# A change to a kernel

A Trainium2 kernel in raw Bass. Each change is traced through the code before it is run; then its result is given, and at the end why.

## The inputs

The reference program's inputs, by name, type and shape:

~~~text
L0_attn_hidden_states: float32 [8, 256, 256]
L0_attn_w_qkv: float32 [256, 768]
L0_attn_b_qkv: float32 [768]
L0_attn_w_proj: float32 [256, 256]
L0_attn_b_proj: float32 [256]
L0_ffn_router_w: float32 [256, 64]
L0_ffn_router_bias: float32 [64]
L0_ffn_wg: float32 [64, 256, 64]
L0_ffn_wu: float32 [64, 256, 64]
L0_ffn_wd: float32 [64, 64, 256]
L0_ffn_swg: float32 [2, 256, 256]
L0_ffn_swu: float32 [2, 256, 256]
L0_ffn_swd: float32 [2, 256, 256]
L1_attn_W_in: float32 [9248, 256]
L1_attn_conv_w: float32 [512, 1, 4]
L1_attn_conv_b: float32 [512]
L1_attn_A_log: float32 [32]
L1_attn_D_param: float32 [512]
L1_attn_dt_bias: float32 [32]
L1_attn_W_out: float32 [256, 512]
L1_ffn_W0: float32 [1024, 256]
L1_ffn_bias0: float32 [1024]
L1_ffn_W1: float32 [256, 1024]
L1_ffn_bias1: float32 [256]
~~~

## The kernel

This version passes the check below. Parts that the changes do not touch are left out, as marked.

~~~python
from contextlib import ExitStack
import concourse.bass as bass
from concourse import mybir
F32 = mybir.dt.float32
F32R = mybir.dt.float32r
BF16 = mybir.dt.bfloat16
F16 = mybir.dt.float16
ALU = mybir.AluOpType
ACT = mybir.ActivationFunctionType
AX = mybir.AxisListType
P = 128
D = 256
KD = D // P
B, S = 8, 256
NT = B * S // P
TOK = B * S
EPS = 1e-5
NH, HD = 16, 16
NE, FE, TOPK = 64, 64, 4
# ... lines 20 to 22 left out
BIG = 3.0e38
SH, SHD, SN = 32, 16, 128
DI = SH * SHD
NC = DI // P
CHUNK = 512
NCH = TOK // CHUNK
TPC = CHUNK // P
FH = 1024
NFH = FH // P
BANKS = (range(100, 150), range(150, 200))
KEPT = range(200, 240)
class Chip:
    def __init__(self, nc):
        self.nc, self.count = nc, 0
        self.bank, self.held, self.kept = 0, [[], []], 0
    def next_stage(self):
        self.bank = 1 - self.bank
        for sem in self.held[self.bank]:
# ... lines 41 to 46 left out
    def sem(self, name):
        self.count += 1
        held = self.held[self.bank]
        held.append(self.nc.alloc_semaphore(f"{name}_{self.count}", num=BANKS[self.bank][len(held)]))
        return held[-1]
# ... lines 52 to 54 left out
    def memory(self, ctx):
        def sb(name, shape, dt=F32):
            self.count += 1
            return ctx.enter_context(self.nc.sbuf_tensor(f"{name}_{self.count}", shape, dt))
        def pb(name, shape):
            self.count += 1
            return ctx.enter_context(self.nc.psum_tensor(f"{name}_{self.count}", shape, F32))
# ... lines 62 to 69 left out
def repeat(eng, times, body):
    body(0)
    with eng.Fori(1, times) as i:
        body(i)
# ... lines 74 to 76 left out
def flat(ap):
    return ap.rearrange("p a b -> p (a b)")
# ... lines 79 to 81 left out
def stage_norm(chip, x, y, xh, xl, ident, add_y, make_norm, half=False, out=None, rows=None, fill=None):
# ... lines 83 to 85 left out
        sb, pb = chip.memory(ctx)
# ... lines 87 to 90 left out
        xn = sb("xn", [P, 2, 2, D])
# ... lines 92 to 95 left out
        var_ready = chip.sem("var_ready")
# ... lines 97 to 103 left out
            xn_ready = chip.sem("xn_ready")
            xn_turned = chip.sem("xn_turned")
# ... lines 106 to 110 left out
        def tiles(g):
            return slice(g * NORM_TILES, (g + 1) * NORM_TILES)
# ... lines 113 to 171 left out
                def scaled(dst, src, norm, t):
                    return nc.scalar.activation(dst, src, ACT.Identity, bias=shift[:, norm, t:t + 1],
                                                scale=rstd[:, norm, t:t + 1])
# ... lines 175 to 227 left out
SHIFT = ALIBI + PARTS
STACK = SHIFT + PARTS
VW = 2 * HD
# ... lines 231 to 239 left out
        sb, pb = chip.memory(ctx)
# ... lines 241 to 244 left out
        xn = sb("xn", [P, 2, 2, D])
        wraw = sb("wraw", [P, KD, 3 * D])
# ... lines 247 to 252 left out
        rest = sb("rest", [P, 2, CHUNK])
# ... lines 254 to 259 left out
        var_ready, rstd_ready = chip.sem("var_ready"), chip.sem("rstd_ready")
        ident_in = chip.sem("ident_in")
        xn_ready, xn_turned = chip.sem("xn_ready"), chip.sem("xn_turned")
        hi_ready, lo_ready = chip.sem("hi_ready"), chip.sem("lo_ready")
        loaded, raw_loaded, split_done = chip.sem("loaded"), chip.sem("raw_loaded"), chip.sem("split_done")
# ... lines 265 to 269 left out
        def tiles(g):
            return slice(g * FRONT, (g + 1) * FRONT)
# ... lines 272 to 356 left out
                def values(t):
                    if t >= 2:
                        pe.wait_ge(v_out, t - 1)
                    terms = [(a, w, k) for k in range(KD) for a, w in ((xh, wh), (xh, wl), (xl, wh))]
                    for m, (a, w, k) in enumerate(terms):
                        last = nc.tensor.matmul(pv[t % 2][:], a[:, k, t * P:(t + 1) * P], w[:, k, 2 * D:],
                                                start=(m == 0), stop=(m == len(terms) - 1))
                    last.then_inc(v_done, 1)
# ... lines 365 to 436 left out
                def split(n):
                    high, mid, _ = (parts[:, n % PARTBUFS, m, :] for m in split_order(n))
                    dve.wait_ge(qk_whole, n + 1)
                    if n >= 2:
                        dve.wait_ge(qk_parts, n - 1)
                    nc.vector.tensor_tensor(rest[:, n % 2, :], whole[:, n % 2, :], high, ALU.subtract
                                            ).then_inc(qk_rest, 1)
                    dve.wait_ge(qk_rest, n + 1)
                    nc.vector.tensor_copy(mid, rest[:, n % 2, :]).then_inc(qk_mid, 1)
# ... lines 446 to 477 left out
HALF = NH // 2
UNITS = 2 * B
QUADS = 4
HEADS = [2 * g + odd for odd in range(2) for g in range(QUADS)]
ROOM = 6
# ... lines 483 to 485 left out
S_BANKS, T_BANKS = 2, 3
LAG_PV, AT_TURN, AT_NORM, AT_PROJ, AT_ADD = 2, 0, 3, 5, 6
def load_stack(sp, qk_dram, stack, in_loaded, u):
    seq, k = u // 2, u % 2
    for side in range(2):
        src = qk_dram[side, k, :, :, seq * S:(seq + 1) * S]
# ... lines 492 to 500 left out
        sb, pb = chip.memory(ctx)
        wproj, bproj, identb, mask = (consts[n] for n in ("wproj", "bproj", "identb", "causal_add"))
# ... lines 503 to 516 left out
        loaded, in_loaded = consts["loaded"], consts["in_loaded"]
# ... lines 518 to 598 left out
                def values(n):
                    u, odd = n // HALF, n % HALF // QUADS
                    seq, k = u // 2, u % 2
                    pe.wait_ge(exped, n + 1)
                    if not odd and u >= 2:
                        pe.wait_ge(normed, u - 1)
                    for m, (lo, col) in enumerate(((0, 0), (P, S))):
                        for side in range(2):
                            for g in range(QUADS):
                                h = k * HALF + 2 * g + odd
                                left_side = (vpad[:, 2 * seq + m, h * VW:(h + 1) * VW], ones[:, odd, :])[side]
                                last = nc.tensor.matmul(
                                    po[u % 2][g * VW:(g + 1) * VW, side, lo:S], left_side,
                                    probT[:, (n - QUADS + 1 + g) % HELD, col:col + S - lo],
                                    start=(not odd and m == 0 and side == 0), stop=(odd == 1 and m == 1),
                                    skip_group_check=True)
                    last.then_inc(pv_done, 1)
# ... lines 616 to 715 left out
QUAD = 4
NQ = SLOT_TILES // QUAD
COPIES = 3 * QUAD
DEEP = 3
WEXP = D + P
# ... lines 721 to 724 left out
        sb, _ = chip.memory(room)
        xh, xl = (sb(name, [P, KD, TOK], F32R) for name in ("xh", "xl"))
        rows = sb("rows", [P, NT, D])
        stage_norm(chip, x, y, xh, xl, ident, True, True, rows=rows, fill=fill)
        stage_route(chip, rows, xh, xl, y, ident, xs, xs_clear, t, ins)
    with ExitStack() as room:
        sb, _ = chip.memory(room)
        weights = sb("weights", [P, NE, WEXP])
        stage_slots(chip, ident, xs, ys, weights, t, ins)
def stage_route(chip, rows, xh, xl, y, ident, xs, xs_clear, t, ins):
    nc = chip.nc
    chip.next_stage()
    TB = 8
    HALF = TB * NE
# ... lines 739 to 741 left out
    with ExitStack() as ctx:
        sb, pb = chip.memory(ctx)
        wraw = sb("wraw", [P, KD, NE])
        wh = sb("wh", [P, KD, NE], F32R)
        wl = sb("wl", [P, KD, NE], F32R)
        bias = sb("bias", [P, NE])
        sums = sb("sums", [P, 2, P], BF16)
# ... lines 749 to 759 left out
        total = sb("total", [P, NT])
# ... lines 761 to 766 left out
        before = sb("before", [P, NE])
# ... lines 768 to 782 left out
        loaded, chain = chip.sem("loaded"), chip.sem("router_chain")
# ... lines 784 to 788 left out
        s_loaded, none_set = chip.sem("s_loaded"), chip.sem("none_set")
# ... lines 790 to 793 left out
        with nc.Block() as block:
# ... lines 795 to 863 left out
                def body(c):
                    first = isinstance(c, int)
                    for s in range(SHARED):
                        pe.wait_ge(s_split, s + 1)
                        if not (first and s < 2):
                            pe.wait_ge(silu_done, c * SHARED + (s - 1))
                        hidden(pg[s % 2], s, 0, c, gate_done)
                        after(pe, prod_done, c * SHARED + s)
                        hidden(pu, s, D, c, up_done)
                        if s:
                            down(c, s - 1)
                        elif not first:
                            down(c - 1, SHARED - 1)
# ... lines 877 to 900 left out
            def _(dve):
# ... lines 902 to 909 left out
                for n in range(NT // TB):
                    half = slice(n * TB, (n + 1) * TB)
# ... lines 912 to 938 left out
                for n in range(2):
                    half = slice(n * TB, (n + 1) * TB)
# ... lines 941 to 990 left out
def stage_slots(chip, ident, xs, ys, weights, t, ins):
# ... lines 992 to 994 left out
    with ExitStack() as ctx:
        sb, pb = chip.memory(ctx)
# ... lines 997 to 1004 left out
        py = [[pb(f"py{n}{k}", [P, QUAD, P]) for k in range(KD)] for n in range(2)]
        w_loaded = [chip.sem("w_loaded") for _ in range(NE // QUAD)]
        x_loaded = [chip.sem("x_loaded") for _ in range(DEEP)]
# ... lines 1008 to 1015 left out
        with nc.Block() as block:
# ... lines 1017 to 1104 left out
            def _(act):
# ... lines 1106 to 1111 left out
                for g in range(NQ + 1):
# ... lines 1113 to 1119 left out
                    if g >= 1:
# ... lines 1121 to 1123 left out
                        nc.scalar.activation(yg[:, (g - 1) % 2, :, 0:P], py[(g - 1) % 2][0][:],
                                             ACT.Copy).then_inc(y_out[0], 1)
            @block.vector
            def _(dve):
# ... lines 1128 to 1133 left out
                for g in range(NQ + 1):
# ... lines 1135 to 1144 left out
                    if g >= 1:
# ... lines 1146 to 1148 left out
                        nc.vector.tensor_copy(yg[:, (g - 1) % 2, :, P:D], py[(g - 1) % 2][1][:]).then_inc(y_out[1], 1)
TAPS = 4
# ... lines 1151 to 1154 left out
MID_KINDS = 2
OF_Y, OF_X = range(MID_KINDS)
def stage_mid(chip, x, y, xh, xl, ys, moe, t, ident, ins):
# ... lines 1158 to 1160 left out
    val = t["val"].rearrange("p v (t n) -> p v t n", n=P)
    with ExitStack() as ctx:
        sb, pb = chip.memory(ctx)
        back = sb("back", [P, BACK, TOPK, D])
        stats = sb("stats", [P, MID_KINDS, NT, 6])
# ... lines 1166 to 1172 stand in the diff
        tri = sb("tri", [P, 2, P])
        chan = sb("chan", [P, NC, TAPS + 1])
        dt_bias = sb("dt_bias", [SH, 1])
        rate = sb("rate", [P, SH])
        pad = sb("pad", [P, NC, CHUNK // S, TAPS - 1 + S])
        conv = sb("conv", [P, NC, CHUNK // S, S])
        valT = sb("valT", [P, 2, CHUNK])
        gate = sb("gate", [P, 2, CHUNK])
        z = sb("z", [SH, TOK])
# ... lines 1182 to 1193 left out
        var_ready, rstd_ready = chip.sem("var_ready"), chip.sem("rstd_ready")
        y_scaled, xn_ready, xn_turned = chip.sem("y_scaled"), chip.sem("xn_ready"), chip.sem("xn_turned")
        hi_ready, lo_ready = chip.sem("hi_ready"), chip.sem("lo_ready")
        loaded, raw_loaded, split_done = chip.sem("loaded"), chip.sem("raw_loaded"), chip.sem("split_done")
        padded, proj_done, taken = chip.sem("padded"), chip.sem("proj_done"), chip.sem("taken")
        conv_link, silu_done = chip.sem("conv_link"), chip.sem("silu_done")
        val_turned, val_out = chip.sem("val_turned"), chip.sem("val_out")
        val_stored = [chip.sem("val_stored") for _ in range(2)]
# ... lines 1202 to 1208 stand in the diff
            return slice(g * TPC, (g + 1) * TPC)
        def convolved(c, v):
            return c * CONVS + (v // 2 + 1) * 2 * (TAPS - 1) - 1 + v % 2
        with nc.Block() as block:
            @block.sync
            def _(sp):
                sp.dma_start(wraw[:], ins["w_in"]).then_inc(raw_loaded, 16)
                for dst, src in ((tri, "tri"), (chan, "chan"), (dt_bias, "dt_bias"), (rate, "rate_log")):
                    sp.dma_start(dst[:], ins[src]).then_inc(loaded, 16)
                def body(c):
                    for v in range(NC):
                        sp.wait_ge(taken, c * CB_IN + (2 * v + 2))
                        sp.dma_start(t["gate"][v, :, bass.ts(c, CHUNK)], gate[:, v % 2, :]
                                     ).then_inc(gate_stored[v % 2], 16)
                    for v in range(NC):
# ... lines 1224 to 1230 stand in the diff
                    sp.wait_ge(val_stored[n], NCH * NC // 2 * 16)
                    sp.wait_ge(gate_stored[n], NCH * NC // 2 * 16)
                sp.wait_ge(cum_stored, 16)
            @block.gpsimd
            def _(pool):
# ... lines 1236 to 1245 left out
                def deviations(kind, g):
                    pool.wait_ge(var_ready, MID_KINDS * g + kind + 1)
                    link(nc.gpsimd.tensor_tensor(rstd[:, kind, tiles(g)], var[:, kind, tiles(g)], power[:], ALU.pow))
                    nc.gpsimd.tensor_tensor(shift[:, kind, tiles(g)], negmean[:, kind, tiles(g)],
                                            rstd[:, kind, tiles(g)], ALU.mult).then_inc(rstd_ready, 1)
# ... lines 1251 to 1253 left out
                nc.gpsimd.memset(pad[:, :, :, 0:TAPS - 1], 0.0).then_inc(padded, 1)
                for g in range(NCH):
                    near = [i for i in range((g + 1) * TPC, (g + 2) * TPC) if i < NT]
                    first = (1, 1, 2, 0)[g]
# ... lines 1258 to 1262 left out
                    deviations(OF_X, g)
                    for i in near[first + 1:]:
                        fetch(i)
            @block.tensor
            def _(pe):
                def turn(c):
                    for i in range(2):
                        pe.wait_ge(xn_ready, c * 2 + (i + 1))
                        after(pe, lo_ready, c * 2)
# ... lines 1272 to 1278 stand in the diff
                    pe.wait_ge(lo_ready, c * 2 + 2)
                    for n, blk in enumerate(BLOCKS):
# ... lines 1281 to 1284 left out
                        for m, (w, a, k) in enumerate(parts):
# ... lines 1286 to 1289 left out
                def values(c, some):
                    for v in some:
                        pe.wait_ge(silu_done, c * NC + (v + 1))
                        if v >= 2:
                            pe.wait_ge(val_out, c * NC + (v - 1))
                        else:
                            after(pe, val_out, c * NC)
                        for n in range(TPC):
                            last = nc.tensor.transpose(pv[v % 2][:, n * P:(n + 1) * P],
                                                       valT[:, v % 2, n * P:(n + 1) * P], ident[:])
                        last.then_inc(val_turned, 1)
                def body(c):
                    project(c)
                    values(c, (0, 1))
                    turn(c + 1)
# ... lines 1305 to 1311 stand in the diff
                for n in range(NT):
                    last = nc.tensor.transpose(pt[:, n, :], z[:, n * P:(n + 1) * P], ident[0:SH, 0:SH])
# ... lines 1314 to 1318 left out
                pe.wait_ge(val_out, NCH * NC)
                for n in range(NT):
                    last = nc.tensor.matmul(pcT[n // TPC][:, (n % TPC) * P:(n % TPC + 1) * P], ld_tok[:, n, :],
# ... lines 1322 to 1325 left out
            def _(act):
                def scaled(dst, src, kind, i):
                    return nc.scalar.activation(dst, src, ACT.Identity, bias=shift[:, kind, i:i + 1],
                                                scale=rstd[:, kind, i:i + 1])
                def scale_y(g):
                    act.wait_ge(rstd_ready, MID_KINDS * g + OF_Y + 1)
                    for i in range(g * TPC, (g + 1) * TPC):
                        last = scaled(y[:, i, :], y[:, i, :], OF_Y, i)
                    last.then_inc(y_scaled, 1)
# ... lines 1335 to 1344 stand in the diff
                        nc.scalar.activation(xh[:, :, b * S:(b + 1) * S], turned[b % 2][:],
                                             ACT.Copy).then_inc(hi_ready, 1)
                def take(c, some):
                    for n in some:
                        blk = BLOCKS[n]
                        act.wait_ge(proj_done, c * CB_IN + n + 1)
                        src = pin[n % 3]
                        halves = src[:].rearrange("p (b s) -> p b s", s=S)
                        if blk < NC:
                            if c:
                                act.wait_ge(silu_done, (c - 1) * NC + blk + 1)
                            nc.scalar.activation(pad[:, blk, :, TAPS - 1:], halves, ACT.Copy)
                            last = nc.scalar.activation(conv[:, blk, :, :], halves, ACT.Identity,
                                                        bias=chan[:, blk, TAPS:TAPS + 1],
# ... lines 1359 to 1365 left out
                        else:
                            last = nc.scalar.activation(z[:, c * CHUNK:(c + 1) * CHUNK], src[0:SH, :], ACT.Identity,
                                                        bias=dt_bias[:, 0:1])
                        last.then_inc(taken, 1)
                def silu(c, v):
                    use = c * NC // 2 + v // 2
                    act.wait_ge(conv_link, convolved(c, v))
                    if use:
                        act.wait_ge(val_stored[v % 2], use * 16)
                        act.wait_ge(val_turned, c * NC + v - 1)
                    nc.scalar.activation(valT[:, v % 2, :], conv[:, v, :, :].rearrange("p b s -> p (b s)"),
                                         ACT.Silu).then_inc(silu_done, 1)
                def values(c, v):
                    act.wait_ge(val_turned, c * NC + v + 1)
                    nc.scalar.activation(val[:, v, c * TPC:(c + 1) * TPC, :],
                                         pv[v % 2][:].rearrange("p (t n) -> p t n", n=P), ACT.Copy).then_inc(val_out, 1)
                act.wait_ge(loaded, CONSTS * 16)
                act.wait_ge(padded, 1)
# ... lines 1384 to 1412 left out
            def _(dve):
# ... lines 1414 to 1426 left out
                def statistics(src, kind, g):
# ... lines 1428 to 1432 left out
                    both, diff, m2, sq, total = (small[:, i, :] for i in range(5))
# ... lines 1434 to 1451 left out
                def convolve(c, first):
                    n = c * CONVS + first * (TAPS - 1)
                    dve.wait_ge(taken, c * CB_IN + BLOCKS.index(first + 1) + 1)
                    for k in range(TAPS - 2, -1, -1):
                        for v in (first, first + 1):
                            if k < TAPS - 2:
                                dve.wait_ge(conv_link, n - 1)
                            dst = conv[:, v, :, :]
                            nc.vector.scalar_tensor_tensor(dst, pad[:, v, :, k:k + S], chan[:, v, k:k + 1], dst,
                                                           ALU.mult, ALU.add).then_inc(conv_link, 1)
                            n += 1
                dve.wait_ge(raw_loaded, 16)
                nc.vector.tensor_copy(flat(wh[:]), flat(wraw[:])).then_inc(split_done, 1)
# ... lines 1465 to 1467 left out
                dve.wait_ge(loaded, CONSTS * 16)
# ... lines 1469 to 1490 left out
                nc.vector.tensor_scalar(t["negcum"][:], pcum, -1.0, None, ALU.mult)
                nc.vector.tensor_copy(t["rest"][:], prest)
                for c in range(1, NCH, 2):
                    dve.wait_ge(sums_done, c + 2)
                    nc.vector.tensor_copy(cum[:, c * CHUNK:(c + 1) * CHUNK], pcT[c]).then_inc(cum_out, 1)
def stage_ssm(chip, x, xh, xl, y, ys, moe, ident, ins):
    with ExitStack() as outer:
        sb, _ = chip.memory(outer)
        t = {
            "val": sb("val", [P, NC, TOK]),
            "negcum": sb("negcum", [P, NT, SH]),
            "rest": sb("rest", [P, B, SH]),
# ... lines 1503 to 1511 stand in the diff
ORDER = [2 * g + odd for odd in range(2) for g in range(GROUPS)]
# ... lines 1513 to 1522 stand in the diff
    val = t["val"].rearrange("p v (t n) -> p v t n", n=P)
    out = t["val"]
    padded = y.rearrange("p t d -> p (t d)").rearrange("p (h t n) -> p h t n", h=PER, n=2 * SHD)
    WCOL = 2 * KD * P
    with ExitStack() as ctx:
        sb, pb = chip.memory(ctx)
# ... lines 1529 to 1548 stand in the diff
        gate_loaded = [chip.sem("gate_loaded") for _ in range(2)]
# ... lines 1550 to 1560 stand in the diff
                def weights(i):
# ... lines 1562 to 1567 stand in the diff
                    b, c = m // NCH, m % NCH
                    if m >= 2:
                        sp.wait_ge(z_out, m - 1)
                    cols = slice(c * CHUNK, (c + 1) * CHUNK)
                    sp.dma_start(gate[:, m % 2, :], t["gate"][b, :, cols]).then_inc(gate_loaded[m % 2], 16)
# ... lines 1573 to 1599 stand in the diff
                    if b:
                        pool.wait_ge(c_done, (b - 1) * BLK_STEPS + (NCH - 1) * PER + j + 1)
                    nc.gpsimd.tensor_tensor(wh[:, j, :], wraw[:, i % 2, :], none[:].broadcast_to([P, WCOL]),
                                            ALU.add).then_inc(w_half, 1)
                    pool.wait_ge(w_half, i + 1)
                    nc.gpsimd.tensor_tensor(wl[:, j, :], wraw[:, i % 2, :], wh[:, j, :].bitcast(F32),
                                            ALU.subtract).then_inc(w_split, 1)
                def values(b, j):
                    h = ORDER[j]
# ... lines 1609 to 1626 stand in the diff
                    for m, (w, a, k) in enumerate(parts):
                        col = (what * KD + k) * P
                        last = nc.tensor.matmul(bank[:], w[:, j, col:col + P], a[:, k, c * CHUNK:(c + 1) * CHUNK],
                                                start=(m == 0), stop=(m == len(parts) - 1))
                    last.then_inc(done, 1)
                def products(n):
                    pe.wait_ge(b_out, n + 1)
# ... lines 1634 to 1667 stand in the diff
                            pe.wait_ge(b_out, n)
                        project(pbT, n, 0, b_done)
                        if n >= 1:
                            pe.wait_ge(c_out, n)
                        project(pcT, n, 1, c_done)
                    if 1 <= n <= HEAD_STEPS:
                        products(n - 1)
                    if n >= 2 and (n - 2) % GROUPS == GROUPS - 1:
# ... lines 1676 to 1719 stand in the diff
                    dve.wait_ge(y_done, 2 * m + 2)
                    dve.wait_ge(gate_loaded[m % 2], (m // 2 + 1) * 32)
                    nc.vector.scalar_tensor_tensor(direct[:, m % 2, :], direct[:, m % 2, :], skip[:, b:b + 1],
                                                   py[m % 2][:], ALU.mult, ALU.add).then_inc(z_half, 1)
# ... lines 1724 to 1740 stand in the diff
                take(HEAD_STEPS // PER - 1)
BACK_KINDS = 3
LN_Y, LN_X, LN_END = range(BACK_KINDS)
def stage_back(chip, t, x, y, xh, ident, ins):
    nc = chip.nc
    chip.next_stage()
    zT = t["val"]
    WCOL = 2 * D
    DEEP_HID = 4
    PAIRS_C = TPC // 2
    with ExitStack() as ctx:
        sb, pb = chip.memory(ctx)
        wout = sb("wout", [P, NC, D])
        wraw = sb("wraw", [P, NFH, WCOL])
# ... lines 1755 to 1766 left out
        xn = sb("xn", [P, 2, 2, D])
# ... lines 1768 to 1771 left out
        out_loaded, loaded = chip.sem("out_loaded"), chip.sem("loaded")
# ... lines 1773 to 1776 left out
        var_ready, rstd_ready = chip.sem("var_ready"), chip.sem("rstd_ready")
        y_scaled, end_scaled = chip.sem("y_scaled"), chip.sem("end_scaled")
        xn_rounded, xn_ready, xn_turned, hi_ready = (chip.sem(n) for n in ("xn_rounded", "xn_ready", "xn_turned",
# ... lines 1780 to 1789 left out
        def tiles(g):
            return slice(g * TPC, (g + 1) * TPC)
        with nc.Block() as block:
# ... lines 1793 to 1876 left out
            def _(act):
# ... lines 1878 to 1880 left out
                def scaled(dst, src, kind, i):
                    return nc.scalar.activation(dst, src, ACT.Identity, bias=shift[:, kind, i:i + 1],
                                                scale=rstd[:, kind, i:i + 1])
# ... lines 1884 to 1899 left out
                def gelu(g, n):
# ... lines 1901 to 1904 left out
                    nc.scalar.activation(act16[:, n % 2, :], ph[n % 2][:], ACT.Gelu,
                                         bias=bias0[:, n:n + 1]).then_inc(gelu_done, 1)
# ... lines 1907 to 1940 left out
            def _(dve):
                link = linker(dve, chain)
                def statistics(src, kind, g):
# ... lines 1944 to 1948 left out
                    both, diff, m2, sq, total = (small[:, i, :] for i in range(5))
# ... lines 1950 to 2002 left out
def program(nc, io):
    with ExitStack() as mem:
        chip = Chip(nc)
        x = mem.enter_context(nc.sbuf_tensor("x", [P, NT, D], F32))
        y = mem.enter_context(nc.sbuf_tensor("y", [P, NT, D], F32))
        ident = mem.enter_context(nc.sbuf_tensor("ident", [P, P], F32))
# ... lines 2009 to 2011 left out
        sb, _ = chip.memory(mem)
# ... lines 2013 to 2022 left out
        with ExitStack() as att:
# ... lines 2024 to 2032 left out
                "loaded": chip.kept_sem("att_loaded"),
            }
            qk_dram = nc.dram_tensor("qk_parts", (2, KD, len(PAIRS), P, TOK), BF16).ap()
            with ExitStack() as first:
                sb, _ = chip.memory(first)
                xh, xl = (sb(name, [P, KD, TOK], F32R) for name in ("xh", "xl"))
# ... lines 2039 to 2042 left out
        sb, _ = chip.memory(mem)
        xh, xl = (sb(name, [P, KD, TOK], F32R) for name in ("xh", "xl"))
# ... lines 2045 to 2054 left out
    w, bias = a["L0_attn_w_qkv"], a["L0_attn_b_qkv"]
# ... lines 2056 to 2087 left out
    sums = np.ones((P, 2, P), np.float32)
    sums[:, 0] = ~low & ~np.eye(P, dtype=bool)
    out["sums"] = sums.astype(np.dtype("bfloat16"))
    first = np.arange(NE, dtype=np.float32) * P
# ... lines 2092 to 2106 left out
    masked = np.where(low.T, 0.0, -BIG)
# ... lines 2108 to 2131 left out
~~~

## The check

Each version is built for the chip and then run in the instruction-level simulator with its race detector on. The run must end, and the outputs must be finite and agree with the reference within bounds. A version can fail by a data race, a semaphore race, a deadlock, NaN or inf, wrong values, a read of memory that it has not written, or a refusal by the build. The simulator fills memory that was never written with NaN and refuses most reads of bytes that still belong to an earlier tile.

## Change 1, to the kernel above

~~~diff
--- before.py
+++ after.py
@@ -1166,7 +1166,6 @@
         small = sb("small", [P, 5, TPC])
         power = sb("power", [P, TPC])
         negmean, var, rstd, shift = (sb(n, [P, MID_KINDS, NT]) for n in ("negmean", "var", "rstd", "shift"))
-        xn = sb("xn", [P, 2, 2, D])
         wraw = sb("wraw", [P, KD, CB_IN * P])
         wh = sb("wh", [P, KD, CB_IN * P], F32R)
         wl = sb("wl", [P, KD, CB_IN * P], F32R)
@@ -1202,7 +1201,7 @@
         gate_stored = [chip.sem("gate_stored") for _ in range(2)]
         act_link, soft_done, ld_done = chip.sem("act_link"), chip.sem("soft_done"), chip.sem("ld_done")
         z_turned, sums_done = chip.sem("z_turned"), chip.sem("sums_done")
-        cum_out, cum_stored = chip.sem("cum_out"), chip.sem("cum_stored")
+        cum_out, cum_stored, x_stored = chip.sem("cum_out"), chip.sem("cum_stored"), chip.sem("x_stored")
         CONSTS = 4
         CONVS = NC * (TAPS - 1)
         def tiles(g):
@@ -1224,7 +1223,11 @@
                         sp.wait_ge(silu_done, c * NC + (v + 1))
                         sp.dma_start(t["valT"][v, :, bass.ts(c, CHUNK)], valT[:, v % 2, :]
                                      ).then_inc(val_stored[v % 2], 16)
-                repeat(sp, NCH, body)
+                for c in range(NCH):
+                    sp.wait_ge(var_ready, MID_KINDS * c + OF_X + 1)
+                    sp.dma_start(t["x"][:, tiles(c), :], x[:, tiles(c), :]).then_inc(x_stored, 16)
+                    body(c)
+                sp.wait_ge(x_stored, NCH * 16)
                 sp.wait_ge(cum_out, NCH)
                 sp.dma_start(t["cum"], cum[:]).then_inc(cum_stored, 16)
                 for n in range(2):
@@ -1272,7 +1275,7 @@
                         for n in range(2):
                             for k in range(KD):
                                 last = nc.tensor.transpose(turned[i][:, k, n * P:(n + 1) * P],
-                                                           xn[:, i, n, k * P:(k + 1) * P], ident[:])
+                                                           y[:, c * TPC + 2 * i + n, k * P:(k + 1) * P], ident[:])
                         last.then_inc(xn_turned, 1)
                 parts = [(w, a, k) for k in range(KD) for w, a in ((wh, xh), (wh, xl), (wl, xh))]
                 def project(c):
@@ -1305,7 +1308,8 @@
                     values(c, (2, 3))
                 pe.wait_ge(split_done, 2)
                 turn(0)
-                repeat(pe, NCH - 1, body)
+                for c in range(NCH - 1):
+                    body(c)
                 project(NCH - 1)
                 values(NCH - 1, range(NC))
                 pe.wait_ge(taken, NCH * CB_IN)
@@ -1335,10 +1339,8 @@
                 def normal(g):
                     act.wait_ge(rstd_ready, MID_KINDS * g + OF_X + 1)
                     for b in range(2 * g, 2 * g + 2):
-                        if b >= 2:
-                            act.wait_ge(xn_turned, b - 1)
-                        scaled(xn[:, b % 2, 0, :], x[:, 2 * b, :], OF_X, 2 * b)
-                        scaled(xn[:, b % 2, 1, :], x[:, 2 * b + 1, :], OF_X, 2 * b + 1).then_inc(xn_ready, 1)
+                        scaled(y[:, 2 * b, :], x[:, 2 * b, :], OF_X, 2 * b)
+                        scaled(y[:, 2 * b + 1, :], x[:, 2 * b + 1, :], OF_X, 2 * b + 1).then_inc(xn_ready, 1)
                 def high_part(g):
                     for b in range(2 * g, 2 * g + 2):
                         act.wait_ge(xn_turned, b + 1)
@@ -1503,9 +1505,10 @@
             "cum": chip.nc.dram_tensor("ssm_cum", (SH, TOK), F32).ap(),
             "gate": chip.nc.dram_tensor("ssm_gate", (NC, P, TOK), F32).ap(),
             "valT": chip.nc.dram_tensor("ssm_val", (NC, P, TOK), F32).ap(),
+            "x": chip.nc.dram_tensor("ssm_x", (P, NT, D), F32).ap(),
         }
         stage_mid(chip, x, y, xh, xl, ys, moe, t, ident, ins)
-        stage_ssm_heads(chip, xh, xl, y, t, ins)
+        stage_ssm_heads(chip, x, xh, xl, y, t, ins)
         stage_back(chip, t, x, y, xh, ident, ins)
 GROUPS = 4
 PER = 2 * GROUPS
@@ -1513,10 +1516,11 @@
 BLK_STEPS = NCH * PER
 HEAD_STEPS = NC * BLK_STEPS
 BPC = CHUNK // S
-REACH = S + P
-KEEP = 2 * GROUPS
-CUMS = 6
-def stage_ssm_heads(chip, xh, xl, y, t, ins):
+KEEP = GROUPS + 2
+CUMS = 5
+EARLY = SH // 2
+NEXT_W = PER - 2
+def stage_ssm_heads(chip, x, xh, xl, y, t, ins):
     nc = chip.nc
     chip.next_stage()
     negcum, rest = t["negcum"], t["rest"]
@@ -1529,20 +1533,27 @@
         wraw = sb("wraw", [P, 2, WCOL])
         wh = sb("wh", [P, PER, WCOL], F32R)
         wl = sb("wl", [P, PER, WCOL], F32R)
-        mask = sb("mask", [P, S])
+        mask = sb("mask", [P, P])
         skip = sb("skip", [P, NC])
         bT = sb("bT", [P, 2, CHUNK])
         cT = sb("cT", [P, 2, CHUNK])
         cumrow = sb("cumrow", [P, CUMS, CHUNK])
-        masked = sb("masked", [P, 2, BPC, REACH])
-        decay = sb("decay", [P, 2, BPC, REACH])
-        mixT = sb("mixT", [P, KEEP, BPC, REACH])
+        masked = sb("masked", [P, 2, CHUNK])
+        decay = sb("decay", [P, 2, CHUNK])
+        grown = sb("grown", [P, 2, BPC, P])
+        cS = sb("cS", [P, KEEP, BPC, P])
+        mixT = sb("mixT", [P, KEEP, CHUNK])
         gate = sb("gate", [P, 2, CHUNK])
         direct = sb("direct", [P, 2, CHUNK])
+        late = sb("late", [P, SH - EARLY, KD * P])
+        pick = sb("pick", [P, 2, 2 * SHD])
         none = sb("none", [P, 1])
+        early = x.rearrange("p t d -> p (t d)").rearrange("p (h c) -> p h c", c=KD * P)
         pbT, pcT = pb("pbT", [P, CHUNK]), pb("pcT", [P, CHUNK])
-        pcb = [[pb(f"pcb{n}{q}", [P, REACH]) for q in range(BPC)] for n in range(2)]
+        pcb = [pb(f"pcb{n}", [P, CHUNK]) for n in range(2)]
         py = [pb(f"py{n}", [P, CHUNK]) for n in range(2)]
+        pstate = pb("pstate", [P, B * SHD])
+        psum = pcb + py
         loaded = chip.sem("loaded")
         w_loaded = [chip.sem("w_loaded") for _ in range(2)]
         cum_loaded = [chip.sem("cum_loaded") for _ in range(CUMS)]
@@ -1550,11 +1561,23 @@
         w_half, w_split = chip.sem("w_half"), chip.sem("w_split")
         b_done, c_done = chip.sem("b_done"), chip.sem("c_done")
         b_out, c_out, dec_masked, dec_out = (chip.sem(n) for n in ("b_out", "c_out", "dec_masked", "dec_out"))
+        grown_out, c_scaled = chip.sem("grown_out"), chip.sem("c_scaled")
         cb_done, mix_out = chip.sem("cb_done"), chip.sem("mix_out")
         y_done, z_half, z_out = chip.sem("y_done"), chip.sem("z_half"), chip.sem("z_out")
         v_ready, none_set, zeros_set = chip.sem("v_ready"), chip.sem("none_set"), chip.sem("zeros_set")
+        rest_out, decayed, summed = chip.sem("rest_out"), chip.sem("decayed"), chip.sem("summed")
+        sums_out = [chip.sem("sums_out") for _ in range(KD)]
+        state_done, state_out, x_loaded = chip.sem("state_done"), chip.sem("state_out"), chip.sem("x_loaded")
+        pick_set = chip.sem("pick_set")
         def place(n):
             return n // BLK_STEPS, n // PER % NCH, n % PER
+        def sums(head):
+            return early[:, head, :] if head < EARLY else late[:, head - EARLY, :]
+        def states_at(n):
+            if n < PER:
+                return n
+            b, j = (n + NEXT_W) // BLK_STEPS, (n + NEXT_W) % BLK_STEPS
+            return b * PER + j if 0 < b < NC and j < PER else None
         with nc.Block() as block:
             @block.sync
             def _(sp):
@@ -1562,6 +1585,7 @@
                     b, j = i // PER, i % PER
                     if i >= 2:
                         sp.wait_ge(w_split, i - 1)
+                        sp.wait_ge(state_done, i - 1)
                     sp.dma_start(wraw[:, i % 2, :], ins["w_bc"][b * PER + ORDER[j], :, :]
                                  ).then_inc(w_loaded[i % 2], 16)
                 def streams(m):
@@ -1573,27 +1597,33 @@
                     sp.dma_start(direct[:, m % 2, :], t["valT"][b, :, cols]).then_inc(gate_loaded[m % 2], 16)
                 for i in range(2):
                     weights(i)
-                for dst, src in ((mask, "mask_turned"), (skip, "skip")):
-                    sp.dma_start(dst[:], ins[src]).then_inc(loaded, 16)
+                sp.dma_start(mask[:], ins["mask_turned"][:, 0:P]).then_inc(loaded, 16)
+                sp.dma_start(skip[:], ins["skip"]).then_inc(loaded, 16)
                 for n in range(HEAD_STEPS):
                     b, c, j = place(n)
                     if n >= CUMS:
                         sp.wait_ge(dec_masked, n - CUMS + 1)
+                        sp.wait_ge(grown_out, n - CUMS + 1)
                     row = t["cum"][b * PER + ORDER[j]:b * PER + ORDER[j] + 1, c * CHUNK:(c + 1) * CHUNK]
                     sp.dma_start(cumrow[:, n % CUMS, :], row.broadcast_to([P, CHUNK])
                                  ).then_inc(cum_loaded[n % CUMS], 16)
-                    if n < PER - 2:
-                        weights(n + 2)
-                    if c == NCH - 1 and b + 1 < NC:
-                        weights((b + 1) * PER + j)
+                    i = n + 2 if n < PER - 2 else states_at(n + 2)
+                    if i is not None and i >= 2:
+                        weights(i)
                     if j == 2:
                         streams(n // PER)
+                    if n == EARLY // PER * BLK_STEPS + PER:
+                        sp.wait_ge(y_done, EARLY // PER * NCH * 2)
+                        sp.dma_start(x[:], t["x"]).then_inc(x_loaded, 16)
+                sp.wait_ge(x_loaded, 16)
             @block.gpsimd
             def _(pool):
                 chip.clear_old()
                 nc.gpsimd.memset(none[:], 0.0).then_inc(none_set, 1)
-                nc.gpsimd.memset(padded, 0.0).then_inc(zeros_set, 1)
-                pool.wait_ge(none_set, 1)
+                nc.gpsimd.memset(pick[:], 0.0).then_inc(none_set, 1)
+                pool.wait_ge(none_set, 2)
+                for odd in range(2):
+                    nc.gpsimd.memset(pick[:, odd, odd * SHD:(odd + 1) * SHD], 1.0).then_inc(pick_set, 1)
                 def split(b, j):
                     i = b * PER + j
                     pool.wait_ge(w_loaded[i % 2], (i // 2 + 1) * 16)
@@ -1609,18 +1639,48 @@
                     at = h % 2 * SHD
                     nc.gpsimd.tensor_copy(padded[:, j, :, at:at + SHD], val[:, b, :, h * SHD:(h + 1) * SHD]
                                           ).then_inc(v_ready, 1)
-                for b in range(NC):
+                for j in range(2):
+                    split(0, j)
+                pool.wait_ge(summed, KD * B)
+                nc.gpsimd.memset(padded, 0.0).then_inc(zeros_set, 1)
+                for j in range(2, GROUPS):
+                    split(0, j)
+                pool.wait_ge(zeros_set, 1)
+                for j in range(GROUPS):
+                    values(0, j)
+                for j in range(GROUPS, PER):
+                    split(0, j)
+                for j in range(GROUPS, PER):
+                    values(0, j)
+                for b in range(1, NC):
                     for j in range(PER):
                         split(b, j)
                     for half in range(2):
-                        if b == 0:
-                            pool.wait_ge(zeros_set, 1)
-                        else:
-                            pool.wait_ge(y_done, (b - 1) * 2 * NCH + 2 * (NCH - 1) + half + 1)
+                        pool.wait_ge(y_done, (b - 1) * 2 * NCH + 2 * (NCH - 1) + half + 1)
                         for j in range(half * GROUPS, (half + 1) * GROUPS):
                             values(b, j)
             @block.tensor
             def _(pe):
+                def total(q, k):
+                    n = q * KD + k
+                    pe.wait_ge(decayed, q + 1)
+                    if n >= len(psum):
+                        pe.wait_ge(sums_out[k], (n - len(psum)) // KD + 1)
+                    nc.tensor.matmul(psum[n % len(psum)][:], y[:, 2 * q, k * P:(k + 1) * P],
+                                     mixT[:, q % KEEP, :], start=True, stop=True).then_inc(summed, 1)
+                def states(i):
+                    b, j = i // PER, i % PER
+                    pe.wait_ge(w_loaded[i % 2], (i // 2 + 1) * 16)
+                    if i == 0:
+                        for k in range(KD):
+                            pe.wait_ge(sums_out[k], B)
+                    else:
+                        pe.wait_ge(state_out, i)
+                    for k in range(KD):
+                        last = nc.tensor.matmul(pstate[:], wraw[:, i % 2, k * P:(k + 1) * P],
+                                                sums(b * PER + ORDER[j])[:, k * P:(k + 1) * P],
+                                                start=(k == 0), stop=(k == KD - 1))
+                    last.then_inc(state_done, 1)
                 def project(bank, n, what, done):
                     _, c, j = place(n)
                     parts = [(w, a, k) for k in range(KD) for w, a in ((wh, xh), (wh, xl), (wl, xh))]
@@ -1634,34 +1694,45 @@
                     pe.wait_ge(c_out, n + 1)
                     if n >= 2:
                         pe.wait_ge(mix_out, n - 1)
-                    for q in range(BPC):
-                        o = q * S
-                        nc.tensor.matmul(pcb[n % 2][q][:, 0:S], bT[:, n % 2, o:o + P], cT[:, n % 2, o:o + S],
-                                         start=True, stop=True)
-                        last = nc.tensor.matmul(pcb[n % 2][q][:, S:REACH], bT[:, n % 2, o + P:o + S],
-                                                cT[:, n % 2, o + P:o + S], start=True, stop=True)
+                    for i in range(TPC):
+                        o = slice(i * P, (i + 1) * P)
+                        last = nc.tensor.matmul(pcb[n % 2][:, o], bT[:, n % 2, o], cT[:, n % 2, o],
+                                                start=True, stop=True)
                     last.then_inc(cb_done, 1)
                 def outputs(n):
                     b, c, j = place(n)
                     chunk, odd = n // PER, j // GROUPS
                     pe.wait_ge(mix_out, n + 1)
+                    pe.wait_ge(c_scaled, n + 1)
                     pe.wait_ge(v_ready, b * PER + j + 1)
+                    pe.wait_ge(state_out, b * PER + j + 1)
                     if not odd and chunk >= 2:
                         pe.wait_ge(z_out, chunk - 1)
                     bank = py[chunk % 2]
+                    for i in range(TPC):
+                        for g in range(GROUPS):
+                            last = nc.tensor.matmul(
+                                bank[g * 32:(g + 1) * 32, i * P:(i + 1) * P],
+                                padded[:, odd * GROUPS + g, c * TPC + i, :],
+                                mixT[:, (n - GROUPS + 1 + g) % KEEP, i * P:(i + 1) * P],
+                                start=(not odd and i == 0), stop=(odd == 1), skip_group_check=True)
                     for q in range(BPC):
-                        for m, (lo, hi, col) in enumerate(((0, S, 0), (P, S, S))):
-                            for g in range(GROUPS):
-                                first = not odd and q == 0 and m == 0
-                                last = nc.tensor.matmul(
-                                    bank[g * 32:(g + 1) * 32, q * S + lo:q * S + hi],
-                                    padded[:, odd * GROUPS + g, c * TPC + 2 * q + m, :],
-                                    mixT[:, (n - GROUPS + 1 + g) % KEEP, q, col:col + hi - lo],
-                                    start=first, stop=(odd == 1 and m == 1), skip_group_check=True)
+                        at = (c * BPC + q) * 2 * SHD
+                        for g in range(GROUPS):
+                            head = b * PER + ORDER[odd * GROUPS + g]
+                            last = nc.tensor.matmul(
+                                bank[g * 32:(g + 1) * 32, q * S + P:(q + 1) * S],
+                                sums(head)[:, at:at + 2 * SHD], cS[:, (n - GROUPS + 1 + g) % KEEP, q, :],
+                                start=False, stop=(odd == 1), skip_group_check=True)
                     last.then_inc(y_done, 1)
+                for q in range(B):
+                    for k in range(KD):
+                        total(q, k)
                 for n in range(HEAD_STEPS + 2):
                     if n < HEAD_STEPS:
                         b, c, j = place(n)
+                        if states_at(n) is not None:
+                            states(states_at(n))
                         if c == 0:
                             pe.wait_ge(w_split, b * PER + j + 1)
                         if n >= 1:
@@ -1676,44 +1747,86 @@
                         outputs(n - 2)
             @block.scalar
             def _(act):
-                for n in range(HEAD_STEPS):
+                nc.scalar.activation(flat(rest[:]), flat(rest[:]), ACT.Exp).then_inc(rest_out, 1)
+                def decays(n):
                     b, c, j = place(n)
                     head = b * PER + ORDER[j]
                     act.wait_ge(dec_masked, n + 1)
                     if n >= 2:
                         act.wait_ge(mix_out, n - 1)
-                    for q in range(BPC):
-                        seq = c * BPC + q
-                        one = slice(head, head + 1)
-                        for lo, bias in ((0, negcum[:, 2 * seq, one]), (P, rest[:, seq, one]),
-                                         (S, negcum[:, 2 * seq + 1, one])):
-                            last = nc.scalar.activation(decay[:, n % 2, q, lo:lo + P], masked[:, n % 2, q, lo:lo + P],
-                                                        ACT.Exp, bias=bias)
+                        act.wait_ge(c_scaled, n - 1)
+                    for i in range(TPC):
+                        o = slice(i * P, (i + 1) * P)
+                        last = nc.scalar.activation(decay[:, n % 2, o], masked[:, n % 2, o], ACT.Exp,
+                                                    bias=negcum[:, c * TPC + i, head:head + 1])
                     last.then_inc(dec_out, 1)
+                    act.wait_ge(cum_loaded[n % CUMS], (n // CUMS + 1) * 16)
+                    row = cumrow[:, n % CUMS, :].rearrange("p (q l) -> p q l", l=S)
+                    nc.scalar.activation(grown[:, n % 2, :, :], row[:, :, P:S], ACT.Exp).then_inc(grown_out, 1)
+                for q in range(B):
+                    n = q * KD
+                    act.wait_ge(summed, n + 1)
+                    at = slice(q * SHD, (q + 1) * SHD)
+                    src = psum[n % len(psum)][:].rearrange("p (h d) -> p h d", d=SHD)
+                    nc.scalar.activation(early[:, :, at], src[:, 0:EARLY, :], ACT.Copy)
+                    nc.scalar.activation(late[:, :, at], src[:, EARLY:SH, :], ACT.Copy).then_inc(sums_out[0], 1)
+                for n in range(HEAD_STEPS):
+                    decays(n)
                     act.wait_ge(b_done, n + 1)
                     if n >= 2:
                         act.wait_ge(cb_done, n - 1)
                     nc.scalar.activation(bT[:, n % 2, :], pbT[:], ACT.Copy).then_inc(b_out, 1)
             @block.vector
             def _(dve):
+                def decayed_values(q):
+                    if q >= KEEP:
+                        dve.wait_ge(summed, (q - KEEP + 1) * KD)
+                    dst = mixT[:, q % KEEP, :].rearrange("p (v h d) -> p v h d", v=NC, d=SHD)
+                    src = val[:, :, 2 * q, :].rearrange("p v (h d) -> p v h d", d=SHD)
+                    for v in range(NC):
+                        last = nc.vector.tensor_tensor(
+                            dst[:, v, :, :], src[:, v, :, :], rest[:, q, v * PER:(v + 1) * PER].unsqueeze(2)
+                            .broadcast_to([P, PER, SHD]), ALU.mult)
+                    last.then_inc(decayed, 1)
+                def keep_sums(q):
+                    n = q * KD + 1
+                    dve.wait_ge(summed, n + 1)
+                    at = slice(P + q * SHD, P + (q + 1) * SHD)
+                    src = psum[n % len(psum)][:].rearrange("p (h d) -> p h d", d=SHD)
+                    nc.vector.tensor_copy(early[:, :, at], src[:, 0:EARLY, :])
+                    nc.vector.tensor_copy(late[:, :, at], src[:, EARLY:SH, :]).then_inc(sums_out[1], 1)
+                def keep_states(i):
+                    b, j = i // PER, i % PER
+                    head = b * PER + ORDER[j]
+                    dve.wait_ge(state_done, i + 1)
+                    nc.vector.tensor_tensor(
+                        sums(head).rearrange("p (q z d) -> p q z d", z=2, d=SHD),
+                        pstate[:].rearrange("p (q d) -> p q d", d=SHD).unsqueeze(2).broadcast_to([P, B, 2, SHD]),
+                        pick[:, head % 2, :].rearrange("p (z d) -> p z d", d=SHD).unsqueeze(1)
+                        .broadcast_to([P, B, 2, SHD]), ALU.mult).then_inc(state_out, 1)
                 def mask_row(n):
                     dve.wait_ge(cum_loaded[n % CUMS], (n // CUMS + 1) * 16)
                     if n >= 2:
                         dve.wait_ge(dec_out, n - 1)
-                    row = cumrow[:, n % CUMS, :].rearrange("p (q l) -> p q l", l=S)
-                    nc.vector.tensor_tensor(masked[:, n % 2, :, 0:S], row, mask[:].unsqueeze(1)
-                                            .broadcast_to([P, BPC, S]), ALU.add)
-                    nc.vector.tensor_tensor(masked[:, n % 2, :, S:REACH], row[:, :, P:S], mask[:, 0:P].unsqueeze(1)
-                                            .broadcast_to([P, BPC, P]), ALU.add).then_inc(dec_masked, 1)
+                    nc.vector.tensor_tensor(masked[:, n % 2, :].rearrange("p (i l) -> p i l", l=P),
+                                            cumrow[:, n % CUMS, :].rearrange("p (i l) -> p i l", l=P),
+                                            mask[:].unsqueeze(1).broadcast_to([P, TPC, P]), ALU.add
+                                            ).then_inc(dec_masked, 1)
                 def mix(n):
                     dve.wait_ge(cb_done, n + 1)
                     dve.wait_ge(dec_out, n + 1)
                     if n >= KEEP:
-                        dve.wait_ge(y_done, n // GROUPS - 1)
-                    for q in range(BPC):
-                        last = nc.vector.tensor_tensor(mixT[:, n % KEEP, q, :], pcb[n % 2][q][:],
-                                                       decay[:, n % 2, q, :], ALU.mult)
-                    last.then_inc(mix_out, 1)
+                        dve.wait_ge(y_done, (n - KEEP) // GROUPS + 1)
+                    nc.vector.tensor_tensor(mixT[:, n % KEEP, :], pcb[n % 2][:], decay[:, n % 2, :], ALU.mult
+                                            ).then_inc(mix_out, 1)
+                def scale_c(n):
+                    dve.wait_ge(grown_out, n + 1)
+                    dve.wait_ge(c_out, n + 1)
+                    if n >= KEEP:
+                        dve.wait_ge(y_done, (n - KEEP) // GROUPS + 1)
+                    second = cT[:, n % 2, :].rearrange("p (q l) -> p q l", l=S)[:, :, P:S]
+                    nc.vector.tensor_tensor(cS[:, n % KEEP, :, :], second, grown[:, n % 2, :, :], ALU.mult
+                                            ).then_inc(c_scaled, 1)
                 def take(m):
                     b, c = m // NCH, m % NCH
                     cols = slice(c * CHUNK, (c + 1) * CHUNK)
@@ -1724,17 +1837,28 @@
                     dve.wait_ge(z_half, m + 1)
                     nc.vector.tensor_tensor(out[:, b, cols], direct[:, m % 2, :], gate[:, m % 2, :],
                                             ALU.mult).then_inc(z_out, 1)
+                dve.wait_ge(rest_out, 1)
+                for q in range(2):
+                    decayed_values(q)
+                for q in range(B):
+                    if q + 2 < B:
+                        decayed_values(q + 2)
+                    keep_sums(q)
                 dve.wait_ge(loaded, 32)
+                dve.wait_ge(pick_set, 2)
                 mask_row(0)
                 for n in range(HEAD_STEPS):
                     if n + 1 < HEAD_STEPS:
                         mask_row(n + 1)
+                    if states_at(n) is not None:
+                        keep_states(states_at(n))
                     dve.wait_ge(c_done, n + 1)
                     if n >= 2:
                         dve.wait_ge(cb_done, n - 1)
                     nc.vector.tensor_copy(cT[:, n % 2, :], pcT[:]).then_inc(c_out, 1)
                     if n >= 1:
                         mix(n - 1)
+                    scale_c(n)
                     if n >= PER + 2 and (n - 2) % PER == 0:
                         take((n - 2) // PER - 1)
                 mix(HEAD_STEPS - 1)
~~~

### Trace

1. Hunks in order.
- stage_mid: `xn` goes. `x_stored` and DRAM `t["x"]` arrive.
- Sync unrolls and stores x per chunk. PE unrolls and transposes from `y`. ACT `normal` writes `y`, and its `xn_turned` wait goes.
- stage_ssm_heads: KEEP 8 to 6, CUMS 6 to 5, REACH gone. New `grown`, `cS`, `late`, `pick`, `early` (a view of x), `pstate`; `psum` names pcb and py.
- New semaphores: grown_out, c_scaled, rest_out, decayed, summed, sums_out, state_done, state_out, x_loaded, pick_set.
- Sync, Pool, PE, ACT and DVE bodies are rewritten around a state per head.

2. Does `normal` overwrite a live y tile? It waits `rstd_ready` 2g+2. Pool raises that after `var_ready` 2g+2, the statistics of x chunk g. The DVE combine of y into x lies in left-out lines; a finished statistic of x implies its inputs were consumed. PE reads tile `c * TPC + 2 * i + n` after `xn_ready` 2c+i+1; tile 2b+n with b=2c+i is the same. Each tile is written once, so the removed slot wait protected only the old two-slot buffer.

3. Is x saved whole? Sync waits `var_ready` 2c+2, stores chunk c, and finally waits 64 = 4·16 on `x_stored`. No printed mid line writes x afterwards. Sync blocked on var_ready(c) has already issued body(c-1), and body(c) needs that chunk's results anyway, so no new cycle forms.

4. Space, in bytes per partition. Outer: x 16384, y 16384, ident 512, xh+xl 32768, val 32768, negcum 2048, rest 1024 = 101888. Heads: wraw 4096, wh+wl 32768, mask 512, skip 16, bT+cT 8192, cumrow 10240, masked+decay 8192, grown 2048, cS 6144, mixT 12288, gate+direct 8192, late 16384, pick 256, none about 32 = 109360. The total is 211248 against about 208 KiB, the usable size given by the Trainium skill's SBUF page. That leaves about 1,600. Program lines 2009 to 2022 are left out, so a small risk stays. PSUM: 2+2+2+1 = 7 banks. Heads semaphores come to about 37 of 50.

5. Is the algebra equal? Formerly the cross block was exp(cumrow[l]+rest[s])·(b_s·c_l)·v_s. Now rest becomes exp(rest), mixT holds exp(rest)·v as 32 heads × 16 = 512 columns, and `total` forms y-tileᵀ·mixT, where y is the normalised input. `states` multiplies by wraw columns k·128, the same b columns `project` uses with what=0. `cS` is c·exp(cum). Both remaining diagonal blocks use negcum tile c·4+i and mask columns 0:128, as before. Head h lands at half `h % 2` through `pick`, matching `padded`. `at` = (2c+q)·32 matches the q,z,d layout.

6. The prologue. `total` n=4 reuses bank 0 after sums_out[0]≥1; n=6 reuses bank 2 after ≥2; n=15 reuses bank 3 after sums_out[1]≥6, i.e. q=5, n=11. ACT reads even n and DVE odd n, so bank owners match. mixT slot 0 at q=6 waits summed 2, both reads of q=0. `states(0)` waits 8 on both sums_out, so PE cannot enter pcb or py before evacuation. DVE's keep_sums(7) waits summed 16 before any `mix`. Pool's memset of padded (y) also waits 16.

7. Written bits. In `outputs`, start is true at i=0 for each g, non-odd only. The PSUM page says this clears the bank in that 32-partition quadrant; i=1..3 then overwrite clear columns, and the cS matmuls accumulate on columns q·256+128 onward. Odd heads add. `products` starts four closed groups in disjoint columns, so cleared bits lose nothing.

8. Do six slots suffice? Group k is consumed at PE n=4k+5. DVE scale_c(6) waits y_done 1, raised at PE n=5, while DVE at 6 already needed c_done 7. scale_c(10) waits 2, raised at n=9. In the last group, outputs(127) comes at PE n=129, after the final mix; the range HEAD_STEPS+2 reaches it. No cycle.

9. Weight prefetch, the likeliest deadlock. weights(i) for i=8..15 runs at sync step i+16 after cum row i+16. It waits state_done i-1, which is states(i-2). For i=10 that is PE n=26, needing state_out 8 from DVE step 7. For i=11 it is PE n=27, needing keep_states(8) in DVE step 26, behind mask_row(27); row 27 is already issued. w_split 10 needs c_done 26, project(25). First trips: weights(2) waits states(0), and weights(3) needs mask_row(1), row 1 issued. All progress. Both wraw readers, Pool and PE, are waited for.

10. Does the x reload clobber live states? It runs at n=72 after y_done 16 = 2·4·2, when blocks 0 and 1 are finished. Blocks 2 and 3 use heads 16..31, in `late`. outputs(63) comes at PE n=65 and needs rows up to about 67; row 72 is out. Sync ends on x_loaded 16.

11. Other reuse. cumrow has two readers, and both dec_masked and grown_out are waited for. grown is guarded by c_scaled n-1 and decay by mix_out n-1. cT slot n is overwritten after cb_done n-1 and after c_done n+1, which PE raises only behind c_out n, the increment of a DVE copy issued after scale_c(n-2) read the slot; the VectorE page has the next op held until the pipe drains. scale_c waits c_out n+1 for its own read. pstate is rewritten only after state_out i. take(0) overwrites val block 0 after y_done 2, which followed v_ready 8 and all decayed reads.

12. Operand rules: keep_states has one PSUM input, three free dimensions and fp32 throughout. Pool touches only SBUF. `pick` and `none` are waited for by count 2.

13. Forecast: no ordering hole or value error was found. The riskiest new access is early/x reuse, closed by `sp.wait_ge(y_done, EARLY // PER * NCH * 2)`. What remains is the thin space margin and the left-out allocations. A pass is expected.

Verdict before the run: it passes the check (chance of passing: 82 in 100).

### Result

The version passed the check. It also gave the right result on a Trainium2 chip.

## Why change 1 passed

A near version failed with a data race:

~~~text
PsumBankConflict: PSUM bank conflict (core 0): Activation READ(pcb0_320) and the earlier DVE READ(pcb0_320) both use PSUM bank 2, partitions 0-31, and nothing orders them: the earlier instruction is DVE instruction #934 and engine Activation is only synchronized with DVE instructions through #925.
Prior Instruction I-15786 : DVE TensorCopy wait:S[summed_355]>=1 out=[dt.float32@late_315_set:[[4096, 128], [256, 16], [1, 16]]] in=[dt.float32@pcb0_320_set+256:[[512, 128], [1, 256]]]  update:S[late_out_357]++1
[cut]
~~~

From that version to this one:

~~~diff
--- before.py
+++ after.py
@@ -1529,5 +1529,4 @@
     padded = y.rearrange("p t d -> p (t d)").rearrange("p (h t n) -> p h t n", h=PER, n=2 * SHD)
     WCOL = 2 * KD * P
-    HEADS_AT_ONCE = SH * SHD
     with ExitStack() as ctx:
         sb, pb = chip.memory(ctx)
@@ -1568,5 +1567,5 @@
         v_ready, none_set, zeros_set = chip.sem("v_ready"), chip.sem("none_set"), chip.sem("zeros_set")
         rest_out, decayed, summed = chip.sem("rest_out"), chip.sem("decayed"), chip.sem("summed")
-        early_out, late_out = chip.sem("early_out"), chip.sem("late_out")
+        sums_out = [chip.sem("sums_out") for _ in range(KD)]
         state_done, state_out, x_loaded = chip.sem("state_done"), chip.sem("state_out"), chip.sem("x_loaded")
         pick_set = chip.sem("pick_set")
@@ -1667,6 +1666,5 @@
                     pe.wait_ge(decayed, q + 1)
                     if n >= len(psum):
-                        pe.wait_ge(early_out, n - len(psum) + 1)
-                        pe.wait_ge(late_out, n - len(psum) + 1)
+                        pe.wait_ge(sums_out[k], (n - len(psum)) // KD + 1)
                     nc.tensor.matmul(psum[n % len(psum)][:], y[:, 2 * q, k * P:(k + 1) * P],
                                      mixT[:, q % KEEP, :], start=True, stop=True).then_inc(summed, 1)
@@ -1675,6 +1673,6 @@
                     pe.wait_ge(w_loaded[i % 2], (i // 2 + 1) * 16)
                     if i == 0:
-                        pe.wait_ge(early_out, KD * B)
-                        pe.wait_ge(late_out, KD * B)
+                        for k in range(KD):
+                            pe.wait_ge(sums_out[k], B)
                     else:
                         pe.wait_ge(state_out, i)
@@ -1766,10 +1764,11 @@
                     row = cumrow[:, n % CUMS, :].rearrange("p (q l) -> p q l", l=S)
                     nc.scalar.activation(grown[:, n % 2, :, :], row[:, :, P:S], ACT.Exp).then_inc(grown_out, 1)
-                for n in range(KD * B):
+                for q in range(B):
+                    n = q * KD
                     act.wait_ge(summed, n + 1)
-                    q, k = n // KD, n % KD
-                    at = k * P + q * SHD
-                    nc.scalar.activation(early[:, :, at:at + SHD], psum[n % len(psum)][:, 0:EARLY * SHD]
-                                         .rearrange("p (h d) -> p h d", d=SHD), ACT.Copy).then_inc(early_out, 1)
+                    at = slice(q * SHD, (q + 1) * SHD)
+                    src = psum[n % len(psum)][:].rearrange("p (h d) -> p h d", d=SHD)
+                    nc.scalar.activation(early[:, :, at], src[:, 0:EARLY, :], ACT.Copy)
+                    nc.scalar.activation(late[:, :, at], src[:, EARLY:SH, :], ACT.Copy).then_inc(sums_out[0], 1)
                 for n in range(HEAD_STEPS):
                     decays(n)
@@ -1790,10 +1789,11 @@
                             .broadcast_to([P, PER, SHD]), ALU.mult)
                     last.then_inc(decayed, 1)
-                def keep_late(n):
+                def keep_sums(q):
+                    n = q * KD + 1
                     dve.wait_ge(summed, n + 1)
-                    q, k = n // KD, n % KD
-                    at = k * P + q * SHD
-                    nc.vector.tensor_copy(late[:, :, at:at + SHD], psum[n % len(psum)][:, EARLY * SHD:HEADS_AT_ONCE]
-                                          .rearrange("p (h d) -> p h d", d=SHD)).then_inc(late_out, 1)
+                    at = slice(P + q * SHD, P + (q + 1) * SHD)
+                    src = psum[n % len(psum)][:].rearrange("p (h d) -> p h d", d=SHD)
+                    nc.vector.tensor_copy(early[:, :, at], src[:, 0:EARLY, :])
+                    nc.vector.tensor_copy(late[:, :, at], src[:, EARLY:SH, :]).then_inc(sums_out[1], 1)
                 def keep_states(i):
                     b, j = i // PER, i % PER
@@ -1844,6 +1844,5 @@
                     if q + 2 < B:
                         decayed_values(q + 2)
-                    for k in range(KD):
-                        keep_late(q * KD + k)
+                    keep_sums(q)
                 dve.wait_ge(loaded, 32)
                 dve.wait_ge(pick_set, 2)
~~~

It holds because each PSUM bank of the prologue has one evacuating engine. `psum = pcb + py` has four banks, and `total` runs over n = q*2+k. ACT takes `n = q * KD`, so even n, which are `pcb0` and `py0`. DVE takes `n = q * KD + 1`, so odd n, which are `pcb1` and `py1`. Each engine copies both head halves of its own bank.

In the near version each n was read by both: ACT copied columns 0 to 255 and DVE copied `pcb0_320_set+256`, 256 elements, both behind `summed`. The message shows DVE at `S[summed_355]>=1`, so n=0. The ACT instruction is cut; it is likely the early copy of n=0, because n=4 had to wait for `late_out`. The columns are disjoint, but the rule, stated by the Trainium skill's PSUM page and by the message, covers bank and quadrant, reads against reads included.

Reuse also holds: `pe.wait_ge(sums_out[k], (n - len(psum)) // KD + 1)` gives 1 at n=4 and 6 at n=15, whose bank was last read at q=5. The main loop's `mix` reads `pcb` on DVE only after `cb_done`, and PE reaches that after waiting in `states(0)` for `sums_out[k]` to reach 8 for both k. ACT's prologue reads are therefore finished by then.

The trace in hindsight. The forecast was right. Step 6 decided it: "ACT reads even n and DVE odd n, so bank owners match", with the reuse counts 1, 2 and 6, which recount correctly.
Step 11 is false in "the VectorE page has the next op held until the pipe drains": that page adds that a next op that is not held starts earlier. The simulator run and the chip run showed no fault there.
Step 4's sum recounts to 211248, with about 1,600 left; it rested on left-out allocations, and the build settles that doubt. Step 2 also rested on left-out lines. Step 13 ranked the x reuse as riskiest; the near version broke at the bank split of step 6.

To carry over. When PSUM evacuation is divided between ACT and DVE, check that concurrent reads are divided by bank (or quadrant) and not by columns of one bank, and that every later user of the bank waits for its evacuating engine.
